# A change to a kernel

A Trainium2 kernel in Tile for eight cores. Each change is traced through the code before it is run; then its result is given, and at the end why.

## The inputs

From the reference program:

~~~python
kernel_name = 'mk_seq_postln_d1_jaxref_r4_fb3145'
~~~

The reference program's inputs, by name, type and shape, before any split over the cores:

~~~text
L0_attn_hidden_states: bfloat16 [8, 2048, 256]
L0_attn_in_proj_w: bfloat16 [1024, 256]
L0_attn_conv1d_w: bfloat16 [512, 4]
L0_attn_conv1d_b: bfloat16 [512]
L0_attn_x_proj_w: bfloat16 [48, 512]
L0_attn_dt_proj_w: bfloat16 [512, 16]
L0_attn_dt_proj_b: bfloat16 [512]
L0_attn_A_log: bfloat16 [512, 16]
L0_attn_D_param: bfloat16 [512]
L0_attn_out_proj_w: bfloat16 [256, 512]
L0_ffn_gate_w: bfloat16 [8, 256]
L0_ffn_ln_w: bfloat16 [256]
L0_ffn_ln_b: bfloat16 [256]
L0_ffn_fc1s: bfloat16 [8, 1024, 256]
L0_ffn_b1s: bfloat16 [8, 1024]
L0_ffn_fc2s: bfloat16 [8, 256, 1024]
L0_ffn_b2s: bfloat16 [8, 256]
~~~

## The kernel

This version passes the check below.

~~~python
from concourse import mybir
import concourse.bass as bass
from concourse.libnrt import PhysicalAddress, get_dma_mask_from_physical, logical_to_physical_core_id
from concourse.masks import make_identity
from concourse.kernels.custom_comms.mesh import tile_mesh_allgather_device, tile_mesh_alltoall_device
F32 = mybir.dt.float32
BF = mybir.dt.bfloat16
I32 = mybir.dt.int32
AF = mybir.ActivationFunctionType
OP = mybir.AluOpType
AX = mybir.AxisListType
ET = mybir.EngineType
PSUM = bass.MemoryType.PSUM
DRAM = bass.MemoryType.DRAM
L, DM, DI, NS = 2048, 256, 512, 16
T = 1024
NCH = T // 128
NE, FF, CAP = 8, 1024, 32
KTOP = 2048.0
EPS = 1e-5
NTH = 7
BASE, SIZE = (0, 12), (12, 4)
GROUPS = [list(range(8))]
def input_shard_spec():
    return {"L0_attn_hidden_states": (("core_a", "core_b", "hbm"), None, None)}
def kernel(tc, ins, outs):
    nc = tc.nc
    I = {k[3:]: v for k, v in ins.items()}
    hid = I["attn_hidden_states"][0]
    with tc.tile_pool(name="const", bufs=1) as cp, tc.tile_pool(name="dram", bufs=1, space=DRAM) as dp:
        ident = cp.tile([128, 128], BF, name="ident")
        make_identity(nc, ident[:])
        xr = cp.tile([128, 16, 264], F32, name="xr")
        yb = cp.tile([128, 16, 256], BF, name="yb")
        st = cp.tile([128, 16, 2], F32, name="st")
        qv = cp.tile([128, 16, 8], F32, name="qv")
        sc = cp.tile([128, 16, 8], F32, name="sc")
        gsb = cp.tile([128, 8], F32, name="gsb")
        ones = cp.tile([128, 128], BF, name="ones")
        nc.vector.memset(ones[:], 1.0)
        mhalf = cp.tile([128, NCH], F32, name="mhalf")
        nc.gpsimd.memset(mhalf[:], -0.5)
        def rsqrt(out, v):
            n = out.shape[1]
            nc.gpsimd.tensor_scalar(out, v, EPS, None, OP.add)
            nc.gpsimd.tensor_tensor(out, out, mhalf[:, 0:n].unsqueeze(2), OP.pow)
        iot = cp.tile([128, CAP, 8], BF, name="iot")
        nc.gpsimd.iota(iot[:], [[1, CAP], [0, 8]], base=0, channel_multiplier=0, allow_small_or_imprecise_dtypes=True)
        tri = cp.tile([128, 128], BF, name="tri")
        nc.gpsimd.affine_select(tri[:], ones[:], pattern=[[1, 128]], compare_op=OP.is_gt, fill=0.0, base=0, channel_multiplier=-1)
        onef = cp.tile([128, 128], F32, name="onef")
        nc.gpsimd.memset(onef[:], 1.0)
        jt, j78, kt, th0, dt8 = (cp.tile([128, NTH], F32, name=k) for k in ("jt", "j78", "kt", "th0", "dt8"))
        for j in range(NTH):
            nc.gpsimd.memset(jt[:, j:j + 1], j + 1.0)
            nc.gpsimd.memset(j78[:, j:j + 1], (j + 1.0) * 7.0 / 8.0)
            nc.gpsimd.memset(kt[:, j:j + 1], 16384.0 - (KTOP if j < 4 else 2 * KTOP))
            nc.gpsimd.memset(th0[:, j:j + 1], 8.0 ** -(j + 1))
            nc.gpsimd.memset(dt8[:, j:j + 1], 8.0 ** -(j + 1) - (8.0 ** -(j + 2) if j < NTH - 1 else 0.0))
        fc1d = dp.tile([8, 128, 2, 1024], BF, name="fc1d")
        fc2d = dp.tile([8, 128, 8, 256], BF, name="fc2d")
        def ln1(h):
            sl = slice(h * NCH, (h + 1) * NCH)
            m, v = st[:, sl, 0:1], st[:, sl, 1:2]
            q, w1, q2, nb, q22, nb2 = (qv[:, sl, i:i + 1] for i in range(6))
            V = nc.vector
            B3 = [128, NCH, 8]
            lt = sc[:, sl, :]
            V.tensor_tensor(lt, gsb[:].unsqueeze(1).broadcast_to(B3), m.broadcast_to(B3), OP.mult)
            V.tensor_tensor(lt, xr[:, sl, 256:264], lt, OP.subtract)
            V.tensor_tensor(lt, lt, q.broadcast_to(B3), OP.mult)
            V.tensor_reduce(w1, lt, AX.X, OP.max)
            V.tensor_tensor(lt, lt, w1.broadcast_to(B3), OP.subtract)
            nc.scalar.activation(lt, lt, AF.Exp)
            V.tensor_reduce(w1, lt, AX.X, OP.add)
            V.reciprocal(w1, w1)
            V.tensor_tensor(lt, lt, w1.broadcast_to(B3), OP.mult)
            yield
            V.tensor_tensor(w1, q, q, OP.mult)
            V.tensor_tensor(w1, w1, v, OP.mult)
            rsqrt(w1, w1)
            yield
            yield
            yield
            V.tensor_tensor(q2, q, w1, OP.mult)
            V.scalar_tensor_tensor(nb, m, -1.0, q2, OP.mult, OP.mult)
            V.tensor_scalar(q22, q, 2.0, None, OP.mult)
            V.scalar_tensor_tensor(nb2, m, -1.0, q22, OP.mult, OP.mult)
            yield
            for c in range(h * NCH, (h + 1) * NCH):
                nc.scalar.activation(yb[:, c, :], xr[:, c, 0:256], AF.Identity, bias=qv[:, c, 3:4], scale=qv[:, c, 2:3])
                nc.scalar.activation(xr[:, c, 0:256], xr[:, c, 0:256], AF.Identity, bias=qv[:, c, 5:6], scale=qv[:, c, 4:5])
                yield
        with tc.tile_pool(name="mw", bufs=1) as mw, \
             tc.tile_pool(name="mm", bufs=2) as mm, \
             tc.tile_pool(name="mps", bufs=2, space=PSUM) as ps, \
             tc.tile_pool(name="yps", bufs=1, space=PSUM) as yps:
            winT = mw.tile([128, 2, 1024], BF, name="winT")
            nc.sync.dma_start_transpose(out=winT[:, :, 0:512], in_=I["attn_in_proj_w"][0:512, :])
            hTs = []
            for h in range(2):
                hT = mm.tile([128, 2, T], BF, name="hT")
                hTs.append(hT)
            nc.sync.dma_start_transpose(out=hTs[0][:], in_=hid[0:T, :])
            nc.sync.dma_start_transpose(out=winT[:, :, 512:1024], in_=I["attn_in_proj_w"][512:1024, :])
            xpT = mw.tile([128, 4, 48], BF, name="xpT")
            nc.sync.dma_start_transpose(out=xpT[:], in_=I["attn_x_proj_w"][:, :])
            wo = mw.tile([128, 4, 272], BF, name="wo")
            nc.sync.dma_start_transpose(out=wo[:, :, 0:256], in_=I["attn_out_proj_w"][:, :])
            nc.sync.dma_start_transpose(out=hTs[1][:], in_=hid[T:2 * T, :])
            cwb = mw.tile([128, 4, 4], BF, name="cwb")
            nc.scalar.dma_start(out=cwb[:], in_=I["attn_conv1d_w"].rearrange("(t p) k -> p t k", p=128))
            vb = mw.tile([128, 3, 4], BF, name="vb")
            with nc.allow_non_contiguous_dma(reason="small vectors"):
                for i, k in enumerate(("attn_conv1d_b", "attn_dt_proj_b", "attn_D_param")):
                    nc.scalar.dma_start(out=vb[:, i, :], in_=I[k].rearrange("(t p) -> p t", p=128))
            dtwn = mw.tile([128, 4, 16], BF, name="dtwn")
            nc.scalar.dma_start(out=dtwn[:], in_=I["attn_dt_proj_w"].rearrange("(t p) k -> p t k", p=128))
            alb = mw.tile([128, 4, 16], BF, name="alb")
            nc.scalar.dma_start(out=alb[:], in_=I["attn_A_log"].rearrange("(t p) k -> p t k", p=128))
            gwn = mw.tile([8, 256], BF, name="gwn")
            nc.scalar.dma_start(out=gwn[:], in_=I["ffn_gate_w"][:, :])
            won = mm.tile([128, 2, 1024], BF, name="wst", bufs=1)[:, :, 0:512]
            nc.scalar.dma_start(out=won, in_=I["attn_out_proj_w"].rearrange("(k p) d -> p k d", p=128))
            cwf = mw.tile([128, 4, 4], F32, name="cwf")
            nc.vector.tensor_copy(cwf[:], cwb[:])
            dgw = mw.tile([128, 4, 4, 128], BF, name="dgw")
            for d in range(1, 4):
                for k in range(4):
                    nc.vector.tensor_scalar(dgw[:, d, k, :], ident[:], cwf[:, d, k:k + 1], None, OP.mult)
            vf = mw.tile([128, 3, 4], F32, name="vf")
            nc.vector.tensor_copy(vf[:], vb[:])
            negA = mw.tile([128, 4, 16], F32, name="negA")
            nc.scalar.activation(negA[:], alb[:], AF.Exp)
            nc.vector.tensor_scalar(negA[:], negA[:], -1.0, None, OP.mult)
            dgD = mw.tile([128, 4, 128], BF, name="dgD")
            dtwT = mw.tile([16, 512], BF, name="dtwT")
            gT = mw.tile([128, 2, 8], BF, name="gT")
            xcar = mw.tile([128, 4, 3], BF, name="xcar")
            hcar = mw.tile([128, 64], F32, name="hcar")
            crow = [dp.tile([16, T], BF, name=f"crow{h}") for h in range(2)]
            def warm_up():
                warm = ps.tile([128, 512], F32, name="warm", tag="misc")
                for i in range(40):
                    nc.tensor.matmul(warm[:, 0:128], ident[:], ident[:], start=True, stop=True)
            def setup_small():
                tp = ps.tile([128, 512], BF, name="tp", tag="misc")
                for d in range(4):
                    nc.tensor.transpose(tp[0:16, d * 128:(d + 1) * 128], dtwn[:, d, :], ident[:])
                nc.vector.tensor_copy(dtwT[:], tp[0:16, 0:512])
            def setup_gate():
                for k in range(4):
                    nc.gpsimd.tensor_scalar(dgw[:, 0, k, :], ident[:], cwf[:, 0, k:k + 1], None, OP.mult)
                for d in range(4):
                    nc.gpsimd.tensor_scalar(dgD[:, d, :], ident[:], vf[:, 2, d:d + 1], None, OP.mult)
                tp = ps.tile([128, 512], BF, name="tp", tag="misc")
                for k in range(2):
                    nc.tensor.transpose(tp[:, k * 8:(k + 1) * 8], gwn[:, k * 128:(k + 1) * 128], ident[0:8, 0:8])
                nc.vector.tensor_copy(gT[:], tp[:, 0:16].rearrange("p (k e) -> p k e", k=2))
                tg = ps.tile([128, 512], F32, name="tg", tag="misc")
                for d in range(4):
                    for k in range(2):
                        nc.tensor.matmul(tg[:, d * 8:(d + 1) * 8], won[:, k, d * 128:(d + 1) * 128], gT[:, k, :], start=(k == 0), stop=(k == 1))
                for k in range(2):
                    nc.tensor.matmul(tg[:, 32:40], ones[:], gT[:, k, :], start=(k == 0), stop=(k == 1))
                nc.vector.tensor_copy(wo[:, :, 256:264], tg[:, 0:32].rearrange("p (k e) -> p k e", k=4))
                nc.vector.tensor_copy(gsb[:], tg[:, 32:40])
            S = {}
            def proj(wide, fill, evac):
                if wide:
                    p = ps.tile([128, T], F32, name="bu")
                    for nb in range(2):
                        fill(p[:, nb * 512:(nb + 1) * 512], nb)
                    evac(p[:], slice(0, T))
                else:
                    for nb in range(2):
                        p = ps.tile([128, 512], F32, name="p", tag="misc")
                        fill(p[:], nb)
                        evac(p[:], slice(nb * 512, (nb + 1) * 512))
                        if nb == 0:
                            yield 0
            def prologue(h):
                hT = hTs[h]
                direct = h == 0
                A = nc.scalar
                xpre = mm.tile([128, 4, T + 4], BF, name="xpre", bufs=1)
                if h == 0:
                    nc.vector.memset(xpre[:, :, 0:3], 0.0)
                else:
                    A.copy(xpre[:, :, 0:3], xcar[:])
                for et in range(4):
                    def fill(p, nb):
                        for k in range(2):
                            nc.tensor.matmul(p, winT[:, k, et * 128:(et + 1) * 128], hT[:, k, nb * 512:(nb + 1) * 512], start=(k == 0), stop=(k == 1))
                    def evac(p, sl):
                        A.copy(xpre[:, et, 3 + sl.start:3 + sl.stop], p)
                    yield from proj(direct, fill, evac)
                    if not direct:
                        yield 0
                if h == 0:
                    nc.vector.tensor_copy(xcar[:], xpre[:, :, T:T + 3])
                us, szs, deltas, xdts, dgB = [], [], [], [], []
                def do_conv(d):
                    u = mm.tile([128, T], BF, name="u", bufs=7)
                    us.append(u)
                    def fill(p, nb):
                        for k in range(4):
                            nc.tensor.matmul(p, dgw[:, d, k, :], xpre[:, d, k + nb * 512:k + nb * 512 + 512], start=(k == 0), stop=(k == 3))
                    def evac(p, sl):
                        A.activation(u[:, sl], p, AF.Silu if direct else AF.Identity, bias=vf[:, 0, d:d + 1])
                    yield from proj(direct, fill, evac)
                def conv_by_taps(d):
                    u = mm.tile([128, T], BF, name="u", bufs=7)
                    us.append(u)
                    acc = mm.tile([128, T], F32, name="dA", bufs=4)
                    nc.vector.tensor_scalar(acc[:], xpre[:, d, 0:T], cwf[:, d, 0:1], vf[:, 0, d:d + 1], OP.mult, OP.add)
                    for k in range(1, 4):
                        nc.vector.scalar_tensor_tensor(acc[:], xpre[:, d, k:k + T], cwf[:, d, k:k + 1], acc[:], OP.mult, OP.add)
                    return u, acc
                def do_z(d):
                    sz = mm.tile([128, T], BF, name="sz", bufs=6)
                    szs.append(sz)
                    def fill(p, nb):
                        for k in range(2):
                            nc.tensor.matmul(p, winT[:, k, 512 + d * 128:512 + (d + 1) * 128], hT[:, k, nb * 512:(nb + 1) * 512], start=(k == 0), stop=(k == 1))
                    def evac(p, sl):
                        A.copy(sz[:, sl], p)
                    yield from proj(False, fill, evac)
                def silus(ts):
                    for t in ts:
                        A.activation(t[:], t[:], AF.Silu)
                if direct:
                    setup_small()
                    u, acc = conv_by_taps(0)
                    for d in range(1, 4):
                        yield from do_conv(d)
                        if d == 1:
                            A.activation(u[:], acc[:], AF.Silu)
                else:
                    for d in range(3):
                        yield from do_conv(d)
                        yield (0, 0, 42)[d]
                    silus(us[0:2])
                    yield 0
                    yield from do_conv(3)
                    yield 46
                    silus(us[2:4])
                    yield 47
                xd = mm.tile([48, T], BF, name="xd", bufs=1)
                def fill(p, nb):
                    for d in range(4):
                        nc.tensor.matmul(p[0:48, :], xpT[:, d, :], us[d][:, nb * 512:(nb + 1) * 512], start=(d == 0), stop=(d == 3))
                def evac(p, sl):
                    if h == 0:
                        for nb in range(2):
                            nc.vector.tensor_copy(xd[:, nb * 512:(nb + 1) * 512], p[0:48, nb * 512:(nb + 1) * 512])
                    else:
                        A.copy(xd[:, sl], p[0:48, :])
                yield from proj(direct, fill, evac)
                if not direct:
                    yield 0
                nc.sync.dma_start(out=crow[h][:], in_=xd[32:48, :])
                bt = mm.tile([128, NCH, 16, 2], BF, name="bt", bufs=2)
                p = ps.tile([128, 512], F32, name="p", tag="misc")
                for c in range(NCH):
                    for d in range(4):
                        nc.tensor.matmul(p[:, c * 16:(c + 1) * 16], us[d][:, c * 128:(c + 1) * 128], xpT[:, d, 16:32], start=(d == 0), stop=(d == 3))
                A.copy(bt[:], p[:, 0:NCH * 16].rearrange("p (c n) -> p c n", n=16).unsqueeze(3).broadcast_to([128, NCH, 16, 2]))
                if not direct:
                    yield 0
                def do_dt(d, now=False):
                    dl = mm.tile([128, T], F32, name="dl", bufs=6)
                    deltas.append(dl)
                    def fill(p, nb):
                        nc.tensor.matmul(p, dtwT[:, d * 128:(d + 1) * 128], xd[0:16, nb * 512:(nb + 1) * 512], start=True, stop=True)
                    def evac(p, sl):
                        A.activation(dl[:, sl], p, AF.Softplus if now else AF.Identity, bias=vf[:, 1, d:d + 1])
                    yield from proj(now, fill, evac)
                def first_xdt():
                    xdt = mm.tile([128, T], BF, name="xdt")
                    nc.vector.tensor_tensor(xdt[:], deltas[0][:], us[0][:], OP.mult)
                    xt = mm.tile([128, NCH, 128], BF, name="xt", bufs=6)
                    tp = ps.tile([128, NCH, 128], BF, name="tp", tag="misc")
                    for c in range(NCH):
                        nc.tensor.transpose(tp[:, c, :], xdt[:, c * 128:(c + 1) * 128], ident[:])
                    nc.vector.tensor_copy(xt[:], tp[:])
                    xdts.append(xt)
                part = {}
                def do_xdt(d, q):
                    if q == 0:
                        part[d] = mm.tile([128, T], BF, name="xdt")
                    sl = slice(q * T // 4, (q + 1) * T // 4)
                    nc.gpsimd.tensor_tensor(part[d][:, sl], deltas[d][:, sl], us[d][:, sl], OP.mult)
                    if q == 3:
                        xt = mm.tile([128, NCH, 128], BF, name="xt", bufs=6)
                        nc.sync.dma_start_transpose(out=xt[:], in_=part.pop(d)[:])
                        xdts.append(xt)
                def do_dgB(n):
                    t = mm.tile([128, NCH, 128], BF, name="dgB", bufs=17)
                    D4 = [128, NCH, 64, 2]
                    nc.vector.tensor_tensor(t[:].rearrange("p c (t i) -> p c t i", i=2), ident[:].rearrange("p (t i) -> p t i", i=2).unsqueeze(1).broadcast_to(D4), bt[:, :, n, :].unsqueeze(2).broadcast_to(D4), OP.mult)
                    dgB.append(t)
                S[h] = (us, szs, deltas, xdts, dgB, do_dgB, do_xdt)
                def plus(ds):
                    for d in ds:
                        A.activation(deltas[d][:], deltas[d][:], AF.Softplus)
                if direct:
                    yield from do_dt(0, True)
                    do_dgB(0)
                    first_xdt()
                    do_dgB(1)
                    yield 1
                    yield from do_dt(1)
                    yield 0
                    setup_gate()
                    yield 0
                    plus([1])
                    yield 6
                    yield from do_z(0)
                    yield 0
                    yield from do_z(1)
                    yield 11
                    silus(szs[0:2])
                    yield 13
                    yield from do_dt(2)
                    yield 0
                    yield from do_dt(3)
                    yield 17
                    plus([2, 3])
                    yield 20
                    yield from do_z(2)
                    yield 0
                    yield from do_z(3)
                    yield 25
                    silus(szs[2:4])
                else:
                    yield from do_dt(0)
                    yield 0
                    yield from do_dt(1)
                    yield 55
                    plus([0, 1])
                    yield 57
                    yield from do_z(0)
                    yield 0
                    yield from do_z(1)
                    yield 62
                    silus(szs[0:2])
                    yield 64
                    yield from do_dt(2)
                    yield 0
                    yield from do_dt(3)
                    yield 69
                    plus([2, 3])
                    yield 76
                    yield from do_z(2)
                    yield 0
                    yield from do_z(3)
                    yield 81
                    silus(szs[2:4])
            def outproj(h, ozs):
                hT = hTs[h]
                for c in range(NCH):
                    if h == 1 and c % 2 == 1:
                        p = ps.tile([128, T], F32, name="bu")
                    else:
                        p = ps.tile([128, 512], F32, name="p", tag="misc")
                    sl = slice(c * 128, (c + 1) * 128)
                    for k in range(2):
                        nc.tensor.matmul(p[:, k * 128:(k + 1) * 128], hT[:, k, sl], ident[:], start=(k == 0), stop=False)
                    for k in range(2):
                        nc.tensor.matmul(p[:, 256:264], hT[:, k, sl], gT[:, k, :], start=False, stop=False)
                    for d in range(4):
                        nc.tensor.matmul(p[:, 0:264], ozs[d][:, sl], wo[:, d, 0:264], start=False, stop=(d == 3))
                    cg = h * NCH + c
                    nc.scalar.copy(xr[:, cg, :], p[:, 0:264])
                    b6 = mm.tile([128, 6], F32, name="b6")
                    nc.vector.bn_stats(b6[:], p[:, 0:256])
                    nc.vector.bn_aggr(st[:, cg, :], b6[:])
                    if h == 0 and c % 4 == 3:
                        rsqrt(qv[:, cg - 3:cg + 1, 0:1], st[:, cg - 3:cg + 1, 1:2])
                    elif h == 1 and c % 2 == 1:
                        rsqrt(qv[:, cg - 1:cg + 1, 0:1], st[:, cg - 1:cg + 1, 1:2])
                    yield
                yield
                yield
            def stage_weights():
                for e in range(8):
                    s1 = mm.tile([128, 2, 1024], BF, name="wst", bufs=1)
                    nc.sync.dma_start_transpose(out=s1[:], in_=I["ffn_fc1s"][e])
                    yield
                    nc.sync.dma_start(out=fc1d[e], in_=s1[:])
                    yield
                    s2 = mm.tile([128, 8, 256], BF, name="wst", bufs=1)
                    nc.sync.dma_start_transpose(out=s2[:], in_=I["ffn_fc2s"][e])
                    yield
                    nc.sync.dma_start(out=fc2d[e], in_=s2[:])
                    yield
            OZ = [[], []]
            live = {}
            def feed(i):
                h, d, n = i // 64, i // 16 % 4, i % 16
                us, szs, deltas, xdts, dgB, do_dgB, _ = S[h]
                cb = mm.tile([128, T], BF, name="cb", bufs=3)
                nc.sync.dma_start(out=cb[:], in_=crow[h][n:n + 1, :].partition_broadcast(128))
                dA = mm.tile([128, T], F32, name="dA", bufs=4)
                nc.scalar.activation(dA[:], deltas[d][:], AF.Exp, scale=negA[:, d, n:n + 1])
                live[i] = [cb, dA]
            def fill(i):
                h, d, n = i // 64, i // 16 % 4, i % 16
                xdts, dgB = S[h][3], S[h][4]
                bu = ps.tile([128, T], F32, name="bu")
                for c in range(NCH):
                    nc.tensor.matmul(bu[:, c * 128:(c + 1) * 128], xdts[d][:, c, :], dgB[n][:, c, :], start=True, stop=True)
                live[i].append(bu)
            def scan(i):
                h, j = i // 64, i % 64
                cb, dA, bu = live[i]
                hh = mm.tile([128, T], BF, name="hh", bufs=3)
                nc.vector.tensor_tensor_scan(hh[:], dA[:], bu[:], 0.0 if h == 0 else hcar[:, j:j + 1], OP.mult, OP.add)
                if h == 0:
                    nc.gpsimd.tensor_copy(hcar[:, j:j + 1], hh[:, T - 1:T])
                gg = mm.tile([128, T], BF, name="gg", bufs=3)
                (nc.vector if i == 127 else nc.gpsimd).tensor_tensor(gg[:], hh[:], cb[:], OP.mult)
                live[i] = gg
            def gather_y(i):
                h, d, n = i // 64, i // 16 % 4, i % 16
                us, szs = S[h][0], S[h][1]
                if n == 0:
                    live["y"] = yps.tile([128, T], F32, name="y")
                y, gg = live["y"], live.pop(i)
                for nb in range(2):
                    nc.tensor.matmul(y[:, nb * 512:(nb + 1) * 512], ident[:], gg[:, nb * 512:(nb + 1) * 512], start=(n == 0), stop=(n == 15))
                if n == 10:
                    for nb in range(2):
                        nc.tensor.matmul(y[:, nb * 512:(nb + 1) * 512], dgD[:, d, :], us[d][:, nb * 512:(nb + 1) * 512], start=False, stop=False)
                if n == 15:
                    oz = mm.tile([128, T], BF, name="oz", bufs=4)
                    for sl in ([slice(0, 512), slice(512, T)] if i == 127 else [slice(0, T)]):
                        nc.vector.tensor_tensor(oz[:, sl], szs[d][:, sl], y[:, sl], OP.mult)
                    OZ[h].append(oz)
            def step(g):
                if g is not None:
                    next(g, None)
            def tail0():
                yield from outproj(0, OZ[0])
                yield from ln1(0)
            XDT = {(0, 1): 5, (0, 2): 19, (0, 3): 27, (1, 0): 56, (1, 1): 62, (1, 2): 72, (1, 3): 82}
            with tc.manual_schedule(engines={ET.Activation, ET.PE, ET.DVE, ET.Pool, ET.SP}):
                pro0, pro1, wts, t0 = prologue(0), prologue(1), stage_weights(), tail0()
                warm_up()
                hold0 = next(pro0)
                feed(0)
                feed(1)
                fill(0)
                hold = 27
                for i in range(130):
                    if i + 2 < 16:
                        S[0][5](i + 2)
                    if 51 <= i < 67:
                        S[1][5](i - 51)
                    if i + 2 < 128:
                        feed(i + 2)
                    if i + 1 < 128:
                        fill(i + 1)
                    if i < 128:
                        scan(i)
                    if i >= 2:
                        gather_y(i - 2)
                    for (xh, xd), i0 in XDT.items():
                        if i0 <= i < i0 + 4:
                            S[xh][6](xd, i - i0)
                    if hold0 <= i:
                        hold0 = next(pro0, 999)
                    if hold <= i:
                        hold = next(pro1, 999)
                    if i >= 70:
                        step(t0)
                    if i % 4 == 3:
                        step(wts)
                for _ in t0:
                    pass
                for _ in wts:
                    pass
                for _ in outproj(1, OZ[1]):
                    pass
        with tc.tile_pool(name="ew", bufs=1) as ew, \
             tc.tile_pool(name="em", bufs=2) as em, \
             tc.tile_pool(name="eps", bufs=1, space=PSUM) as ps:
            fc1 = [ew.tile([128, 2, 1024], BF, name=f"fc1_{e}") for e in range(8)]
            fc2 = [ew.tile([128, 8, 256], BF, name=f"fc2_{e}") for e in range(8)]
            loads = [(t[e], dr[e]) for e in range(8) for t, dr in ((fc1, fc1d), (fc2, fc2d))]
            for t, dr in loads[:2]:
                nc.sync.dma_start(out=t[:], in_=dr)
            l1 = ln1(1)
            next(l1)
            se = ew.tile([128, 8, 16], F32, name="se")
            nc.vector.tensor_copy(se[:], sc[:].rearrange("p c e -> p e c"))
            al = ew.tile([128, 8, 16], F32, name="al")
            tile_mesh_alltoall_device(tc, al[:], se[:], replica_groups=GROUPS)
            og = [ew.tile([128, 8, 1024], BF, name=f"og{i}") for i in range(2)]
            lwb = ew.tile([128, 2, 2], BF, name="lwb")
            with nc.allow_non_contiguous_dma(reason="small vectors"):
                nc.sync.dma_start(out=lwb[:, 0, :], in_=I["ffn_ln_w"].rearrange("(t p) -> p t", p=128))
                nc.sync.dma_start(out=lwb[:, 1, :], in_=I["ffn_ln_b"].rearrange("(t p) -> p t", p=128))
            lw = ew.tile([128, 2, 2], F32, name="lw")
            nc.gpsimd.tensor_copy(lw[:], lwb[:])
            b1n = ew.tile([64, 128], BF, name="b1n")
            nc.sync.dma_start(out=b1n[:], in_=I["ffn_b1s"].rearrange("e (k p) -> (e k) p", p=128))
            b1 = ew.tile([128, 64], F32, name="b1")
            tpb = ps.tile([128, 512], BF, name="tpb", tag="pz", bufs=3)
            nc.tensor.transpose(tpb[:, 0:64], b1n[:], ident[0:64, 0:64])
            nc.scalar.copy(b1[:], tpb[:, 0:64])
            b2 = ew.tile([128, 8, 256], BF, name="b2")
            scb = ew.tile([128, 16, 8], BF, name="scb")
            nc.gpsimd.tensor_copy(scb[:], sc[:])
            mark = dp.tile([2, 16], F32, name="mark")
            hold_loads = tc.manual_schedule(engines={ET.SP})
            hold_loads.__enter__()
            nc.sync.dma_start(out=mark[0:1, :], in_=al[0:1, 0, :])
            nc.sync.dma_start(out=b2[:], in_=I["ffn_b2s"].rearrange("e d -> (e d)").unsqueeze(0).partition_broadcast(128))
            for t, dr in loads[2:13]:
                nc.sync.dma_start(out=t[:], in_=dr)
            alf = al[:].rearrange("p r c -> p (r c)")
            lo = ew.tile([128, 1], F32, name="lo")
            wd = ew.tile([128, 1], F32, name="wd")
            gs = ew.tile([128, 1], F32, name="gs")
            base = ew.tile([128, NTH], F32, name="base")
            jks = [ew.tile([128, 128], BF, name=f"jk{j}") for j in range(NTH + 1)]
            ge = ew.tile([128, NTH], F32, name="ge")
            th = th0
            act_order = tc.manual_schedule(engines={ET.Activation})
            act_order.__enter__()
            for it in range(8):
                cn = em.tile([128, NTH], F32, name="cn")
                for j in range(4, NTH):
                    nc.scalar.activation(jks[j][:], alf, AF.Sign, bias=th[:, j:j + 1], scale=-1.0, accum_out=cn[:, j:j + 1])
                for j in range(4):
                    nc.vector.tensor_scalar(jks[j][:], alf, th[:, j:j + 1], 0.0, OP.is_lt, OP.add, accum_out=cn[:, j:j + 1])
                if it == 1:
                    nc.vector.tensor_scalar(wd[:], lo[:], 7.0 / 8.0, None, OP.mult)
                elif it > 1:
                    nc.vector.scalar_tensor_tensor(lo[:], gs[:], wd[:, 0:1], lo[:], OP.mult, OP.add)
                    nc.vector.tensor_scalar(wd[:], wd[:], 1.0 / 8.0, None, OP.mult)
                if 1 <= it < 7:
                    nc.vector.tensor_scalar(gs[:], wd[:], 1.0 / 8.0, None, OP.mult)
                    nc.vector.tensor_scalar(base[:], jt[:], gs[:, 0:1], lo[:, 0:1], OP.mult, OP.add)
                pc = ps.tile([128, NTH], F32, name="pc", tag="py", bufs=2)
                nc.tensor.matmul(pc[:], onef[:], cn[:], start=True, stop=True)
                if it == 0:
                    nc.vector.scalar_tensor_tensor(ge[:], pc[:], 1.0, kt[:], OP.mult, OP.is_le)
                    nc.vector.scalar_tensor_tensor(jks[NTH][:, 0:NTH], ge[:], 1.0, dt8[:], OP.mult, OP.mult, accum_out=lo[:])
                    th = em.tile([128, NTH], F32, name="th")
                    nc.vector.tensor_scalar(th[:], j78[:], lo[:, 0:1], lo[:, 0:1], OP.mult, OP.add)
                else:
                    nc.vector.scalar_tensor_tensor(ge[:], pc[:], 1.0, kt[:], OP.mult, OP.is_le, accum_out=gs[:])
                    if it < 7:
                        th = em.tile([128, NTH], F32, name="th")
                        nc.vector.scalar_tensor_tensor(th[:], wd[:].broadcast_to([128, NTH]), gs[:, 0:1], base[:], OP.mult, OP.add)
                    else:
                        nc.vector.scalar_tensor_tensor(lo[:], gs[:], wd[:, 0:1], lo[:], OP.mult, OP.add)
                if it == 0:
                    for _ in range(4):
                        next(l1)
                else:
                    next(l1, None)
            tha = ew.tile([128, 8, 1], F32, name="tha")
            tile_mesh_allgather_device(tc, tha[:], lo[:], "R p f -> S p R f", replica_groups=GROUPS)
            for _ in l1:
                pass
            act_order.__exit__(None, None, None)
            hold_loads.__exit__(None, None, None)
            mk = ew.tile([128, 16, 8], BF, name="mk")
            nc.vector.tensor_tensor(mk[:], sc[:], tha[:].rearrange("p e o -> p o e").broadcast_to([128, 16, 8]), OP.is_ge)
            pp = ps.tile([128, 256], F32, name="pp", tag="pz", bufs=3)
            mkf = mk[:].rearrange("p c e -> p (c e)")
            nc.tensor.matmul(pp[:, 0:128], tri[:], mkf, start=True, stop=True)
            nc.tensor.matmul(pp[:, 128:256], ones[:], mkf, start=True, stop=True)
            mxc = ew.tile([128, 1], F32, name="mxc")
            nc.vector.tensor_reduce(mxc[:], pp[:, 128:256], AX.X, OP.max)
            mxi = ew.tile([128, 1], I32, name="mxi")
            nc.vector.tensor_copy(mxi[:], mxc[:])
            warm = ps.tile([128, 512], F32, name="warm", tag="pf", bufs=3)
            for i in range(14):
                nc.tensor.matmul(warm[:, 0:128], ident[:], mkf, start=True, stop=True)
            pos = ew.tile([128, 16, 8], F32, name="pos")
            nc.vector.tensor_scalar(pos[:], mk[:], -1000.0, 1000.0, OP.mult, OP.add)
            nc.vector.tensor_tensor(pos[:], pos[:], pp[:, 0:128].rearrange("p (c e) -> p c e", e=8), OP.add)
            gl = ew.tile([128, 1], F32, name="gl")
            rz = ew.tile([128, 1], F32, name="rz")
            nc.gpsimd.tensor_copy(rz[:], mxc[:])
            s2 = ew.tile([128, 16, 2], F32, name="s2")
            rs = ew.tile([128, 16, 2], F32, name="rs")
            ohw = ew.tile([128, 2, 16, CAP, 8], BF, name="ohw")
            oh, wh = ohw[:, 0], ohw[:, 1]
            og = [t[:] for t in og] + [ohw[:].rearrange("p a c j e -> p (a c j e)").rearrange("p (r f) -> p r f", r=8)]
            def tables(out, slot):
                S4 = [128, 4, CAP, 8]
                pb = em.tile([128, 4, 8], BF, name="pb")
                nc.vector.tensor_copy(pb[:], slot)
                nc.vector.tensor_tensor(out, pb[:].unsqueeze(2).broadcast_to(S4), iot[:].unsqueeze(1).broadcast_to(S4), OP.is_equal)
            def weigh(out, hot, score):
                S4 = [128, 4, CAP, 8]
                nc.vector.tensor_tensor(out, hot, score.unsqueeze(2).broadcast_to(S4), OP.mult)
            def gather(rows, hot, xt, act, c2s):
                for c2 in c2s:
                    for k in range(2):
                        p = ps.tile([128, 2, CAP, 8], F32, name="pg", tag="pf" if act and k == 1 else "pz", bufs=3)
                        for cc in range(2):
                            c = c2 * 2 + cc
                            nc.tensor.matmul(p[:, cc].rearrange("p j e -> p (j e)"), rows[:, c, k * 128:(k + 1) * 128], hot[:, c].rearrange("p j e -> p (j e)"), start=True, stop=True)
                        o = xt[:, k, :, c2 * 2:c2 * 2 + 2, :].rearrange("p e c j -> p c j e")
                        if act and k == 1:
                            nc.scalar.activation(o, p[:], AF.Identity, bias=lw[:, 1, k:k + 1], scale=lw[:, 0, k:k + 1])
                        else:
                            nc.vector.tensor_scalar(o, p[:], lw[:, 0, k:k + 1], lw[:, 1, k:k + 1], OP.mult, OP.add)
            def flip(hot, wT):
                p = ps.tile([128, 8, 128], BF, name="pw", tag="pz", bufs=3)
                for e in range(8):
                    nc.tensor.transpose(p[:, e, :], hot[:, :, :, e].rearrange("p c j -> p (c j)"), ident[:])
                nc.vector.tensor_copy(wT, p[:])
            def up(e, xt, hx, f0, nf):
                n = hx.shape[2]
                p = ps.tile([128, 512], F32, name="pf", tag="pf", bufs=3)
                for f in range(f0, f0 + nf):
                    for k in range(2):
                        nc.tensor.matmul(p[:, (f - f0) * n:(f - f0 + 1) * n], fc1[e][:, k, f * 128:(f + 1) * 128], xt[:, k, e].rearrange("p c j -> p (c j)"), start=(k == 0), stop=(k == 1))
                for f in range(f0, f0 + nf):
                    nc.scalar.activation(hx[:, f, :], p[:, (f - f0) * n:(f - f0 + 1) * n], AF.Gelu_apprx_tanh, bias=b1[:, e * 8 + f:e * 8 + f + 1])
            def down(e, hx, ys):
                for s in range(ys.shape[1]):
                    p = ps.tile([128, 512], F32, name="py", tag="py", bufs=2)
                    for f in range(8):
                        nc.tensor.matmul(p[:, 0:256], hx[:, f, s * 128:(s + 1) * 128], fc2[e][:, f, :], start=(f == 0), stop=(f == 7))
                        if f % 4 == 3:
                            yield
                    nc.vector.tensor_tensor(ys[:, s, e, :], p[:, 0:256], b2[:, e, :], OP.add)
            def combine(c0, wT, ys, pair):
                pz = [ps.tile([128, 512], F32, name="pz", tag="pz", bufs=3) for _ in range(2)]
                for e in range(8):
                    for cc in (pair, pair + 1):
                        r = slice(cc * 32, (cc + 1) * 32)
                        nc.tensor.matmul(pz[cc - pair][:, 0:256], wT[r, e, :], ys[r, e, :], start=(e == 0), stop=(e == 7), tile_position=(cc * 32, 0))
                for cc in (pair, pair + 1):
                    row = xr[:, bass.ds(c0 + cc, 1), 0:256]
                    nc.vector.tensor_tensor(row, row, pz[cc - pair][:, 0:256].unsqueeze(1), OP.add)
            xts = [ew.tile([128, 2, 8, SIZE[g], CAP], BF, name=f"xt{g}") for g in range(2)]
            wTs = [ew.tile([128, SIZE[g] // 4, 8, 128], BF, name=f"wT{g}") for g in range(2)]
            yss = [ew.tile([128, SIZE[g] // 4, 8, 256], BF, name=f"ys{g}") for g in range(2)]
            def experts():
                with tc.manual_schedule(engines={ET.PE, ET.Activation, ET.DVE}):
                    nc.scalar.activation(gl[:], rz[:], AF.Gelu_apprx_tanh)
                    for c0 in (0, 4, 8):
                        tables(oh[:, c0:c0 + 4], pos[:, c0:c0 + 4, :])
                    gather(yb[:, 0:12], oh[:, 0:12], xts[0], True, range(6))
                    tables(oh[:, 12:16], pos[:, 12:16, :])
                    for c0 in (0, 4, 8, 12):
                        weigh(wh[:, c0:c0 + 4], oh[:, c0:c0 + 4], scb[:, c0:c0 + 4])
                    for t in og[0:2]:
                        tf = t.bitcast(F32).rearrange("p r f -> p (r f)")
                        nc.gpsimd.tensor_scalar(tf, rz[:].broadcast_to([128, 4096]), 0.0, None, OP.mult)
                    hxs = {}
                    for u in range(17):
                        dn = None
                        if u > 0:
                            pg, pe = divmod(u - 1, 8)
                            dn = down(pe, hxs[u - 1], yss[pg])
                        if u < 16:
                            g, e = divmod(u, 8)
                            hxs[u] = em.tile([128, 8, SIZE[g] * CAP], BF, name="hx")
                            nf = (1, 4)[g]
                            for f in range(0, 8, nf):
                                up(e, xts[g], hxs[u], f, nf)
                                if dn is not None:
                                    next(dn, None)
                        if dn is not None:
                            for _ in dn:
                                pass
                        if 1 <= u <= 2:
                            gather(yb[:, 12:16], oh[:, 12:16], xts[1], False, [u - 1])
                        elif 4 <= u <= 6:
                            flip(wh[:, (u - 4) * 4:(u - 3) * 4], wTs[0][:, u - 4])
                        elif u == 7:
                            flip(wh[:, 12:16], wTs[1][:, 0])
                        elif 8 <= u <= 14:
                            if u == 8:
                                ctx = slots(6)
                                cc = ctx.__enter__()
                            i = u - 8
                            if i < 6:
                                combine(i // 2 * 4, wTs[0][:, i // 2], yss[0][:, i // 2], i % 2 * 2)
                            if i > 0:
                                j = i - 1
                                finish(j * 2, og[j // 2][:, :, j % 2 * 512:(j % 2 + 1) * 512], cc, cc.sems[j], True)
                            if i < 6:
                                moments(i * 2)
                            else:
                                ctx.__exit__(None, None, None)
                                ctx = slots(2)
                                cc = ctx.__enter__()
                    for i in range(2):
                        combine(12, wTs[1][:, 0], yss[1][:, 0], i * 2)
                        moments(12 + i * 2)
                        finish(12 + i * 2, og[0][:, :, i * 512:(i + 1) * 512], cc, cc.sems[i], False)
                    ctx.__exit__(None, None, None)
            def spill(c0):
                rows, hot, whot = (yss[0][:, i].rearrange("p e d -> p (e d)")[:, 0:1024] for i in range(3))
                rows = rows.rearrange("p (c d) -> p c d", d=256)
                hot, whot = (t.rearrange("p (c j e) -> p c j e", c=4, j=CAP) for t in (hot, whot))
                nc.vector.tensor_copy(rows, yb[:, bass.ds(c0, 4), :])
                tables(hot, pos2[:, bass.ds(c0, 4), :])
                weigh(whot, hot, scb[:, bass.ds(c0, 4), :])
                gather(rows, hot, xts[1], False, range(2))
                flip(whot, wTs[1][:, 0])
                for e in range(8):
                    hx = em.tile([128, 8, 4 * CAP], BF, name="hx")
                    for f in (0, 4):
                        up(e, xts[1], hx, f, 4)
                    for _ in down(e, hx, yss[1]):
                        pass
                for pair in (0, 2):
                    combine(c0, wTs[1][:, 0], yss[1][:, 0], pair)
            def to_first(cc, recv, dst, src):
                for arm in tc.SwitchCoreId([ET.Pool], n=128):
                    r = arm.logical % 8
                    first = logical_to_physical_core_id(arm.logical - r)
                    pa = PhysicalAddress.from_phys(first)
                    cc.remote_dma(dst[:, r, :], src, remote_sem=recv, pid=pa.pnc, routing_id=pa.rid,
                                  dma_engine_mask=get_dma_mask_from_physical(arm.pa.phys, first))
                    if r == 0:
                        n = sum(bin(get_dma_mask_from_physical(logical_to_physical_core_id(arm.logical + q), first)).count("1") for q in range(8))
                        cc.wait_inc(recv, n, acquire=[dst])
            def slots(k):
                return tc.collective(replica_groups=GROUPS, shared_outs=og if k == 6 else og[0:1], sems=k, stream="out", alternate_barrier_sems=True)
            def moments(c0):
                for c in (c0, c0 + 1):
                    b6 = em.tile([128, 6], F32, name="b6")
                    nc.vector.bn_stats(b6[:], xr[:, c, 0:256])
                    nc.vector.bn_aggr(s2[:, c, :], b6[:])
                rsqrt(rs[:, c0:c0 + 2, 0:1], s2[:, c0:c0 + 2, 1:2])
            def finish(c0, dst, cc, recv, early):
                r2, n2 = rs[:, c0:c0 + 2, 0:1], rs[:, c0:c0 + 2, 1:2]
                nc.vector.scalar_tensor_tensor(n2, s2[:, c0:c0 + 2, 0:1], -1.0, r2, OP.mult, OP.mult)
                ob = em.tile([128, 2, 256], BF, name="ob", bufs=3)
                nc.vector.tensor_scalar(ob[:, 0, :], xr[:, c0, 0:256], r2[:, 0], n2[:, 0], OP.mult, OP.add)
                if early:
                    nc.gpsimd.tensor_scalar(ob[:, 1, :], xr[:, c0 + 1, 0:256], r2[:, 1], n2[:, 1], OP.mult, OP.add)
                else:
                    nc.scalar.activation(ob[:, 1, :], xr[:, c0 + 1, 0:256], AF.Identity, bias=n2[:, 1], scale=r2[:, 1])
                to_first(cc, recv, dst, ob[:].rearrange("p c d -> p (c d)"))
                for r in range(8):
                    nc.sync.dma_start(out=outs[0][r, c0 * 128:(c0 + 2) * 128, :].rearrange("(c p) d -> p c d", p=128), in_=dst[:, r, :].rearrange("p (c d) -> p c d", d=256))
            pos2 = ew.tile([128, 16, 8], F32, name="pos2")
            tc.mark_branch_hint_location("spill", "LikelyTaken")
            over = nc.values_load(mxi[0:1, 0:1], min_val=0, max_val=128)
            with tc.If(over > CAP, label="spill"):
                for t, dr in loads[13:]:
                    nc.sync.dma_start(out=t[:], in_=dr)
                nc.vector.tensor_copy(pos2[:], pos[:])
                with tc.For_i(0, 128 // CAP - 1):
                    nc.vector.tensor_scalar(pos2[:], pos2[:], -float(CAP), None, OP.add)
                    with tc.For_i(0, 16, 4) as c0:
                        spill(c0)
            for t, dr in loads[13:]:
                nc.sync.dma_start(out=t[:], in_=dr)
            experts()
~~~

## The check

Each version is built for the chip and then run in the instruction-level simulator with its race detector on. The run must end, and the outputs must be finite and agree with the reference within bounds. A version can fail by a data race, a semaphore race, a deadlock, NaN or inf, wrong values, a read of memory that it has not written, or a refusal by the build. The simulator fills memory that was never written with NaN and refuses most reads of bytes that still belong to an earlier tile. Tile gives a tile its slot at its first write; tiles of one tag take their slots in the order in which the code first writes them, while other ready work may be reordered; a deadlock over slots is found when the kernel is built.

## Change 1, to the kernel above

~~~diff
--- before.py
+++ after.py
@@ -357,32 +357,50 @@
                     yield from do_z(3)
                     yield 81
                     silus(szs[2:4])
-            def outproj(h, ozs):
+            def outproj(h, c, ozs, p):
                 hT = hTs[h]
+                sl = slice(c * 128, (c + 1) * 128)
+                for k in range(2):
+                    nc.tensor.matmul(p[:, k * 128:(k + 1) * 128], hT[:, k, sl], ident[:], start=(k == 0), stop=False)
+                for k in range(2):
+                    nc.tensor.matmul(p[:, 256:264], hT[:, k, sl], gT[:, k, :], start=False, stop=False)
+                for d in range(4):
+                    nc.tensor.matmul(p[:, 0:264], ozs[d][:, sl], wo[:, d, 0:264], start=False, stop=(d == 3))
+            def outproj0():
+                junk = mm.tile([128, 256], BF, name="junk", bufs=1)
+                for c0 in (0, 4):
+                    sl = slice(c0, c0 + 4)
+                    for c in range(c0, c0 + 4):
+                        p = ps.tile([128, 512], F32, name="p", tag="misc")
+                        outproj(0, c, OZ[0], p)
+                        nc.scalar.activation(xr[:, c, 0:256], p[:, 0:256], AF.Identity, accum_out=st[:, c, 0:1])
+                        nc.scalar.copy(xr[:, c, 256:264], p[:, 256:264])
+                        yield
+                    yield
+                    nc.vector.tensor_scalar(qv[:, sl, 6:7], st[:, sl, 0:1], -1.0 / 256, None, OP.mult)
+                    nc.vector.tensor_scalar(st[:, sl, 0:1], st[:, sl, 0:1], 1.0 / 256, None, OP.mult)
+                    for c in range(c0, c0 + 4):
+                        nc.scalar.activation(junk[:], xr[:, c, 0:256], AF.Square, bias=qv[:, c, 6:7], accum_out=st[:, c, 1:2])
+                        yield
+                    yield
+                    nc.vector.tensor_scalar(st[:, sl, 1:2], st[:, sl, 1:2], 1.0 / 256, None, OP.mult)
+                    rsqrt(qv[:, sl, 0:1], st[:, sl, 1:2])
+                    yield
+                yield
+            def outproj1():
                 for c in range(NCH):
-                    if h == 1 and c % 2 == 1:
+                    if c % 2 == 1:
                         p = ps.tile([128, T], F32, name="bu")
                     else:
                         p = ps.tile([128, 512], F32, name="p", tag="misc")
-                    sl = slice(c * 128, (c + 1) * 128)
-                    for k in range(2):
-                        nc.tensor.matmul(p[:, k * 128:(k + 1) * 128], hT[:, k, sl], ident[:], start=(k == 0), stop=False)
-                    for k in range(2):
-                        nc.tensor.matmul(p[:, 256:264], hT[:, k, sl], gT[:, k, :], start=False, stop=False)
-                    for d in range(4):
-                        nc.tensor.matmul(p[:, 0:264], ozs[d][:, sl], wo[:, d, 0:264], start=False, stop=(d == 3))
-                    cg = h * NCH + c
+                    outproj(1, c, OZ[1], p)
+                    cg = NCH + c
                     nc.scalar.copy(xr[:, cg, :], p[:, 0:264])
                     b6 = mm.tile([128, 6], F32, name="b6")
                     nc.vector.bn_stats(b6[:], p[:, 0:256])
                     nc.vector.bn_aggr(st[:, cg, :], b6[:])
-                    if h == 0 and c % 4 == 3:
-                        rsqrt(qv[:, cg - 3:cg + 1, 0:1], st[:, cg - 3:cg + 1, 1:2])
-                    elif h == 1 and c % 2 == 1:
+                    if c % 2 == 1:
                         rsqrt(qv[:, cg - 1:cg + 1, 0:1], st[:, cg - 1:cg + 1, 1:2])
-                    yield
-                yield
-                yield
             def stage_weights():
                 for e in range(8):
                     s1 = mm.tile([128, 2, 1024], BF, name="wst", bufs=1)
@@ -442,7 +460,7 @@
                 if g is not None:
                     next(g, None)
             def tail0():
-                yield from outproj(0, OZ[0])
+                yield from outproj0()
                 yield from ln1(0)
             XDT = {(0, 1): 5, (0, 2): 19, (0, 3): 27, (1, 0): 56, (1, 1): 62, (1, 2): 72, (1, 3): 82}
             with tc.manual_schedule(engines={ET.Activation, ET.PE, ET.DVE, ET.Pool, ET.SP}):
@@ -473,7 +491,7 @@
                         hold0 = next(pro0, 999)
                     if hold <= i:
                         hold = next(pro1, 999)
-                    if i >= 70:
+                    if i >= 84:
                         step(t0)
                     if i % 4 == 3:
                         step(wts)
@@ -481,8 +499,7 @@
                     pass
                 for _ in wts:
                     pass
-                for _ in outproj(1, OZ[1]):
-                    pass
+                outproj1()
         with tc.tile_pool(name="ew", bufs=1) as ew, \
              tc.tile_pool(name="em", bufs=2) as em, \
              tc.tile_pool(name="eps", bufs=1, space=PSUM) as ps:
~~~

### Trace

1. The diff, hunk by hunk.
 - `outproj(h, c, ozs, p)` becomes a plain function: eight matmuls per chunk into `p`, reading `hT`, `gT`, `ozs`, `wo`.
 - `outproj0()` is new. It adds tile `junk` ([128,256] BF, pool `mm`, bufs=1), ScalarE accumulations into `st` columns 0 and 1, and `qv` column 6, and keeps PSUM tag "misc" and a `rsqrt` per four chunks.
 - `outproj1()` keeps the bn_stats form for half 1, with tags "bu" and "misc", and no yields.
 - `tail0` calls `outproj0()`.
 - `if i >= 70: step(t0)` becomes `if i >= 84`.
 - The tail calls `outproj1()` directly.

2. The matmul group. Does the split alter its flags or extents? `p[:, k*128:...]` has `start=(k == 0)`, then columns 256:264 and 0:264 accumulate, ending with `stop=(d == 3)`. These are the same lines in the same order, 264 fp32 columns = 1056 bytes, inside one 2 KiB bank. The start on k=0 clears the whole bank's bits, so k=1 and the gate columns overwrite on first touch, as the Trainium skill's PSUM page says of `first_mm`. Unchanged and sound.

3. The statistics. Is the variance right? The Identity activation writes `xr[:, c, 0:256]` and sums into `st[:, c, 0:1]`. `qv[:, sl, 6:7]` = -sum/256 is written before `st` is scaled to the mean. Square with `bias=qv[:, c, 6:7]` yields (x-mean)^2, summed into `st[:, c, 1:2]`, then scaled by 1/256. That is a population variance, the value that `ln1` takes as `v`. `ln1` uses `qv` columns 0 to 5 only, so column 6 is free in a tile of 8. `xr[:, c, 256:264]` is written by `nc.scalar.copy`. Every byte has a writer before its reader.

4. Does the accumulator output need a cleared `st`? `cn` in the threshold loop is a fresh tile given to `accum_out` with no memset, so the output is overwritten there. ScalarE reads PSUM and writes SBUF, and GpSimd's `rsqrt` touches SBUF only. Operands are legal.

5. Space, in bytes per partition. const: `xr` 16896, `yb` 8192, and the rest 3168, giving 28256. `mw`: 14336. `mm`: hT 8192, wst 4096, xpre 8224, u 14336, dA 16384, sz 12288, xd 2048, bt 1024, dl 24576, xdt 4096, xt 12288, dgB 34816, cb, hh and gg 18432, oz 8192, b6 64, which is 169056; plus junk 512 = 169568. The sum is 212160 against about 208 KiB (about 212,800). It fits with about 650 bytes left.

6. The moved start. Which slots did the old start keep free? `oz = mm.tile([128, T], BF, name="oz", bufs=4)` is made in `gather_y` at n == 15, called with `gather_y(i - 2)`. First trips: i = 17, 33, 49 and 65 (instances 15, 31, 47, 63) fill the four slots, appended to `OZ[0]`. The fifth, instance 79 (h=1, d=0), is made at i = 81.

7. Who reads the first four? Only `outproj(0, c, OZ[0], p)`, each c reading all four through `ozs[d][:, sl]`. Hence `OZ[0][0]` is not free until c = 7. Before the change, c = 0..7 ran at i = 70..77, four iterations ahead of i = 81. After it, the first step is at i = 84. With eleven yields per group of four (4+1+4+1+1), c = 0..3 fall at 84..87 and c = 4..7 at 95..98. All eight readers now come after the fifth `oz` in code order.

8. Could the fifth `oz` simply wait while PE goes on to those readers? The block is `tc.manual_schedule(engines={ET.Activation, ET.PE, ET.DVE, ET.Pool, ET.SP})`, so PE and DVE keep code order. At i = 81, DVE's `tensor_tensor(oz[:, sl], szs[d][:, sl], y[:, sl], OP.mult)` is the first write of the fifth `oz` and needs a slot. At i = 82, PE reaches `gather_y(80)`, n == 0, which makes a new `y` from `yps` with bufs=1. Its first matmul needs the old `y` released, and the reader of the old `y` is that stuck DVE multiply.

9. The cycle: the DVE multiply for instance 79 waits for PE's c = 7 matmuls (issued at i = 98); those stand behind PE's `gather_y(80)` matmul in PE order; that matmul waits for the DVE multiply to read `y`. A second loop exists too: DVE, stopped at i = 81, never issues `scan(82)` and later scans, so the `bu` pair (bufs=2) is not released and PE stops in `fill` as well.

10. Can anything else break the chain? `oz` is a tag of its own with four buffers, and `OZ[0]` keeps all four wanted until c = 7. `step(t0)` is the only caller before the loop's end. No early drain exists.

11. `outproj1()` after the loop has the old body without yields; `for _ in t0: pass` precedes it, so the order of halves is kept. It has no bearing on the cycle.

12. Weighing: the arithmetic, legality and space hold; the slot cycle is fixed by code order and occurs on every schedule that honours it. The forecast is a deadlock over the `oz` slots, found when the kernel is built.

Verdict before the run: it deadlocks (chance of passing: 3 in 100).

### Result

The version deadlocked.

~~~text
concourse.bass_interp.DeadlockException: Deadlock detected!
Tile oz_2500 (needed by I-2501, InstTensorTensor from kernel.py::457) is waiting for a slot of tag 'oz' (without tag= or offset=, a tile's tag is its name) of pool 'mm' (bufs=4); all of that tag's slots are held by oz_1289, oz_1697, oz_2143, oz_896.
Tile y_2521 (needed by I-2522, InstMatmult from kernel.py::450) is waiting for a slot of tag 'y' (without tag= or offset=, a tile's tag is its name) of pool 'yps' (bufs=1); all of that tag's slots are held by y_2170.
Tile cb_2526 (needed by I-2527, InstDMACopy from kernel.py::422) is waiting for a slot of tag 'cb' (without tag= or offset=, a tile's tag is its name) of pool 'mm' (bufs=3); all of that tag's slots are held by cb_2462, cb_2481, cb_2504.
Tile dA_2550 (needed by I-2551, InstActivation from kernel.py::424) is waiting for a slot of tag 'dA' (without tag= or offset=, a tile's tag is its name) of pool 'mm' (bufs=4); all of that tag's slots are held by dA_2464, dA_2483, dA_2506, dA_2528.
If the tiles on a line above must be live at the same time, raise bufs= for their tag or give some of them another tag.
Core 0, ins I-2518, InstTensorScalarPtr from kernel.py::437 deadlocked waiting for instruction I-2501, InstTensorTensor from kernel.py::457 to start in instruction I-2518
Core 0, ins I-2520, InstTensorTensor from kernel.py::441 deadlocked waiting for instruction I-2518, InstTensorScalarPtr from kernel.py::437 to complete in instruction I-2520
Core 0, ins I-2523, InstMatmult from kernel.py::450 deadlocked waiting for instruction I-2522, InstMatmult from kernel.py::450 to start in instruction I-2523
Core 0, ins I-2525, InstTensorTensor from kernel.py::293 deadlocked waiting for instruction I-2520, InstTensorTensor from kernel.py::441 to start in instruction I-2525
Core 0, ins I-2531, InstMatmult from kernel.py::431 deadlocked waiting for instruction I-2523, InstMatmult from kernel.py::450 to start in instruction I-2531
[cut]
~~~

## Trying a fix

Steps 6 to 9 found this: oz_2500, the fifth `oz`, needed by I-2501 (line 457), waits for a slot while oz_896, oz_1289, oz_1697 and oz_2143 hold the slots, and y_2521 (line 450) waits behind y_2170. `if i >= 84` set it off; c = 7 must be traced before i = 81.

~~~diff
--- before.py
+++ after.py
@@ -492,5 +492,5 @@
                     if hold <= i:
                         hold = next(pro1, 999)
-                    if i >= 84:
+                    if i >= 66:
                         step(t0)
                     if i % 4 == 3:
~~~

The fourth `oz` is made at i = 65. Chunks 0 to 3 now fall at 66 to 69 and, eleven steps on, chunks 4 to 7 at 77 to 80, one iteration before the fifth `oz` at 81. The old start of 70 would be too late, with c = 7 at 84. `ln1(0)` starts at 89. No tile is added, so about 650 bytes stay free. The margin is one iteration, and the new statistics have not been run. Chance of passing: 88 in 100.

The patched version passed the check.

The run confirms that 66 frees the slots in time and that the half-0 statistics, grouping and `junk` pass the check; the patched version was not run on a chip. The patch cures the fault for the check. It gives up the later start: `outproj0` now begins 18 iterations before the change's 84 and 4 before the old 70. The try's "c = 7 must be traced before i = 81" is stricter than the cycle requires. A start of 67 would put c = 7 at i = 81, after `gather_y(79)` but still ahead of PE's `gather_y(80)` matmul at i = 82, so this cycle would not close; a start of 68 would put it behind that matmul. Neither was run.

## Why change 1 failed

When all of a tag's slots are held, its next tile can be written only after the last use of one of the tiles that hold them, and under `manual_schedule` a listed engine cannot pass a stuck instruction to reach that use. The message names the tiles that hold the slots, and the check's account says that a tile gets its slot at its first write. Before the change, `outproj` yielded once per chunk from i = 70, so c = 7 was traced at 77, ahead of the fifth `oz` at 81.

On a chip. The build stops while the instructions are being ordered, so no program exists and nothing reaches a chip.

The trace in hindsight. The forecast was right. Steps 6 to 9 decided it, and their iteration counts hold. One aside in step 9 is false.

Step 9's further loop through `bu` is not what the message shows: no `bu` tile is listed as waiting, and `I-2531` stands behind `I-2523`. PE halts at `gather_y(80)` in i = 82 and never reaches `fill(84)` in i = 83, the first `fill` that would lack a `bu` slot, so it does not stop "in `fill` as well".

Step 5's total, 212160 bytes, recounts exactly. The patched version keeps `junk` and builds. Step 4 inferred from `cn` that `accum_out` overwrites; the patched version keeps those `st` accumulations without a memset and passes.

To carry over. When a consumer in a manually ordered loop is moved later or spread out by yields, find the iteration of its last read and compare it with the iteration in which the producer's tag needs its (bufs + 1)th tile. If all of that tag's slots are still held for reads traced later than that, the order is safe only if the last read of one of those tiles is reached by its engine before any instruction that waits, directly or through others, on the (bufs + 1)th tile's first write. Include the order of calls within an iteration.
